# A change to a kernel

A Trainium2 kernel in raw Bass. Each change is traced through the code before it is run; then its result is given, and at the end why.

## The inputs

From the reference program:

~~~python
kernel_name = 'mk_gnn_ffn_d4_gnn_r16_f6a6ba'
~~~

The reference program's inputs, by name, type and shape:

~~~text
x: float32 [3125, 256]
src: int32 [50000]
dst: int32 [50000]
edge_weight: float32 [50000]
L0_ffn_Wg: float32 [256, 8]
L0_ffn_bg: float32 [8]
L0_ffn_bias: float32 [8]
L0_ffn_W1: float32 [8, 256, 512]
L0_ffn_b1: float32 [8, 512]
L0_ffn_W2: float32 [8, 512, 256]
L0_ffn_b2: float32 [8, 256]
L1_gnn_W1: float32 [256, 256]
L1_gnn_att_src1: float32 [1, 4, 64]
L1_gnn_att_dst1: float32 [1, 4, 64]
L1_gnn_b1: float32 [256]
L1_gnn_W2: float32 [256, 256]
L1_gnn_att_src2: float32 [1, 4, 64]
L1_gnn_att_dst2: float32 [1, 4, 64]
L1_gnn_b2: float32 [256]
L1_ffn_router_w: float32 [8, 256]
L1_ffn_w1: float32 [8, 256, 256]
L1_ffn_b1: float32 [8, 256]
L1_ffn_w2: float32 [8, 256, 256]
L1_ffn_b2: float32 [8, 256]
L2_gnn_W: float32 [256, 256]
L2_gnn_b: float32 [256]
L2_gnn_W1: float32 [256, 256]
L2_gnn_b1: float32 [256]
L2_gnn_W2: float32 [256, 256]
L2_gnn_b2: float32 [256]
L2_ffn_W_gat: float32 [256, 16]
L2_ffn_att_src: float32 [4, 4]
L2_ffn_att_dst: float32 [4, 4]
L2_ffn_b_gat: float32 [16]
L2_ffn_ln_gamma: float32 [16]
L2_ffn_ln_beta: float32 [16]
L2_ffn_W1: float32 [4, 256, 512]
L2_ffn_b1: float32 [4, 512]
L2_ffn_W2: float32 [4, 512, 256]
L2_ffn_b2: float32 [4, 256]
L2_ffn_edge_index: int32 [2, 65536]
L3_gnn_W1_l: float32 [256, 256]
L3_gnn_b1: float32 [256]
L3_gnn_W1_r: float32 [256, 256]
L3_gnn_W2_l: float32 [256, 256]
L3_gnn_b2: float32 [256]
L3_gnn_W2_r: float32 [256, 256]
L3_ffn_Wg: float32 [256, 8]
L3_ffn_bg: float32 [8]
L3_ffn_W1: float32 [8, 256, 1024]
L3_ffn_b1: float32 [8, 1024]
L3_ffn_W2: float32 [8, 1024, 256]
L3_ffn_b2: float32 [8, 256]
~~~

## The kernel

This version passes the check below. Parts that the changes do not touch are left out, as marked.

~~~python
import concourse.bass as bass
from concourse import mybir
from collections import namedtuple
from contextlib import ExitStack
F32 = mybir.dt.float32
F16 = mybir.dt.float16
I32 = mybir.dt.int32
U32 = mybir.dt.uint32
U16 = mybir.dt.uint16
ALU = mybir.AluOpType
ACT = mybir.ActivationFunctionType
AX = mybir.AxisListType.X
# ... lines 13 to 17 left out
P = 128
N = 3125
D = 256
KD = D // P
NT = -(-N // P)
NPAD = NT * P
# ... lines 24 to 26 left out
HEADS = 4
# ... lines 28 to 30 left out
GB = 4
# ... lines 32 to 34 left out
RING = 48
GUARD = 60.0
TT = 2 * P
EMAX = 8
# ... lines 39 to 52 left out
def program(nc, a, out):
    LA = Edges("by_src", 50000, 167, 2, False)
    LB = Edges("by_dst", 50000, 0, 0, False)
    LF = Edges("by_ffn_dst", 65536, 96, 1, True)
    TMAX = LF.tiles
    whole = ExitStack()
    with whole:
        scopes = [0]
        spent = []
        def scope(ctx):
# ... lines 63 to 68 left out
            def sb(name, shape, dt=F32):
                return ctx.enter_context(nc.sbuf_tensor(f"{name}_{n}", shape, dt))
            def pb(name, shape, dt=F32):
                return ctx.enter_context(nc.psum_tensor(f"{name}_{n}", shape, dt))
            def sem(name):
                s = nc.alloc_semaphore(f"{name}_{n}")
                ctx.callback(spent.append, s)
                return s
            return sb, pb, sem
        sb, _, sem = scope(whole)
        passed = sem("passed")
        def hold(eng, sem, value):
            eng.wait_ge(sem, value)
            eng.sem_inc(passed, 1)
        def linker(eng, sem, base=0):
# ... lines 84 to 92 left out
        X = sb("X", [P, NT + 1, D])
        ident = sb("ident", [P, P])
        iota_row = sb("iota_row", [P, P])
        before = sb("before", [P, P])
# ... lines 97 to 99 left out
        list_dram = {e.name: nc.dram_tensor(f"list_{e.name}", [e.rows, e.width], F32, kind="Internal").ap()
# ... lines 101 to 110 left out
        W1TAB = D + 1
        WGAT = D + HEADS
        WF = 16 + HEADS
        tab1 = [nc.dram_tensor(f"table_ones{i}", [NPAD, W1TAB], F32, kind="Internal").ap() for i in range(3)]
        tabg = [nc.dram_tensor(f"table_gat{i}", [NPAD, WGAT], F32, kind="Internal").ap() for i in range(2)]
        tabx = nc.dram_tensor("table_gcn", [NPAD, D], F32, kind="Internal").ap()
        tabf = nc.dram_tensor("table_ffn_gat", [NPAD, WF], F32, kind="Internal").ap()
        XD = nc.dram_tensor("rows_by_token", [NPAD, D], F32, kind="Internal").ap()
        YD = nc.dram_tensor("out_by_choice", [2 * NPAD + RT * TT, D], F32, kind="Internal").ap()
        kept = sb("kept", [P, EMAX, NT])
        XN = sb("XN", [P, NT, WGAT + HEADS])
# ... lines 122 to 131 left out
        wgt = {n: sb(f"w_{n}", [P, KD, w]) for n, w in shapes.items()}
        row = {n: sb(f"row_{n}", [P, w]) for n, w in (("gat2", D), ("gcn2", D), ("sage1", D), ("sage2", D), ("gatf", 16), ("gamma", 16), ("beta", 16),
# ... lines 134 to 175 left out
        def rank_scope(sb, pb, sem, e, psR, psT, psn, spare=None):
# ... lines 177 to 223 left out
            link(nc.vector.tensor_scalar(run[:, 0, :], v["psT"][0:NT, 0:C], 1.0 / MEMBER, None, ALU.mult))
# ... lines 225 to 286 left out
                m = nc.tensor.matmul(v["psT"][0:NT, 0:C], v["column"][:, b, :], v["mask"][:, b, :], start=(b == 0), stop=(b == NT - 1))
# ... lines 288 to 327 left out
        def join_quarters(link, e, room, bits, got, there, with_ids):
# ... lines 329 to 331 left out
            T = slice(0, e.tiles)
# ... lines 333 to 381 left out
        def unpack(link, e, room, pieces, HV, extra=None, with_ids=None):
# ... lines 383 to 385 left out
            T = slice(0, e.tiles)
# ... lines 387 to 398 left out
        def setup():
            with ExitStack() as ctx:
                sb, pb, sem = scope(ctx)
# ... lines 402 to 449 left out
                with nc.Block() as block:
# ... lines 451 to 486 left out
                    def _(pool):
                        tail = 50000 - whole_rows * LA.cols
                        nc.gpsimd.memset(key[LA.name][:, tail:], NT * P + P * 7).then_inc(pads, 1)
                        nc.gpsimd.memset(key[LB.name][:, tail:], NT * P + P * 7).then_inc(pads, 1)
# ... lines 491 to 502 left out
                        nc.gpsimd.memset(X[:, NT - 1:NT + 1, :].rearrange("p t d -> p (t d)"), 0.0).then_inc(own, 1)
                        nc.gpsimd.memset(eps[:, :], LN_EPS).then_inc(own, 1)
                        nc.gpsimd.memset(kept[:, :, :], 1.0).then_inc(own, 1)
                        pool.wait_ge(own, 3)
                        nc.gpsimd.memset(kept[:, :, 0:1], 0.0).then_inc(own, 1)
# ... lines 508 to 529 left out
                    def _(dve):
# ... lines 531 to 539 left out
                        for n, (e, dst) in enumerate(((LA, la), (LB, slot_of[LB.name]))):
                            def payload():
# ... lines 542 to 545 left out
                                if e is LA:
                                    link(nc.vector.tensor_copy(rec[:, :, 0], v["tk"][:, 0:BYP]))
                                    quarter_payload(link, v, ewi, parts)
                                    dve.sem_inc(split, 1)
# ... lines 550 to 559 left out
                            dve.sem_inc(spread, 1)
# ... lines 561 to 580 left out
                        join_quarters(link, LA, free[0], bits, [psV[:, k, 0:LA.tiles] for k in range(4)], there, lambda: dve.sem_inc(planed, 1))
# ... lines 582 to 584 left out
                        dve.sem_inc(ids_apart, 1)
# ... lines 586 to 588 left out
                    def _(act):
# ... lines 590 to 601 left out
                        for t in range(NT):
                            nc.scalar.activation(XN[:, t, 0:D], X[:, t, :], ACT.Copy, accum_out=total[:, t:t + 1]).then_inc(totalled, 1)
                        act.wait_ge(totalled, NT)
                        nc.scalar.activation(lower[:, :], total[:, :], ACT.Copy, scale=-1.0 / D).then_inc(lowered, 1)
                        act.wait_ge(lowered, 1)
                        for t in range(NT):
                            nc.scalar.activation(XN[:, t, 0:D], X[:, t, :], ACT.Identity, bias=lower[:, t:t + 1]).then_inc(centred, 1)
                        for t in range(NT):
# ... lines 610 to 612 left out
                            nc.scalar.activation(square[:, t % 2, :], XN[:, t, 0:D], ACT.Square, accum_out=squares[:, t:t + 1]).then_inc(squared, 1)
                        act.wait_ge(squared, NT)
                        nc.scalar.activation(sd[:, :], squares[:, :], ACT.Sqrt, bias=eps[:, 0:1], scale=1.0 / D).then_inc(rooted, 1)
                        act.wait_ge(scaling, 1)
                        for t in range(NT):
                            nc.scalar.activation(XN[:, t, 0:D], XN[:, t, 0:D], ACT.Copy, scale=rstd[:, t:t + 1]).then_inc(normed, 1)
# ... lines 619 to 655 left out
                        ids_by_tile(LA, apart, sel, psB).then_inc(ids_there, 1)
        setup()
        def by_tile(dram):
            return dram.rearrange("(t p) w -> p t w", p=P)
# ... lines 660 to 666 stand in the diff
                sb, pb, sem = scope(ctx)
                st, mv = sb("st", [P, 2, TG, 6]), sb("mv", [P, 2, TG, 2])
                sd, rstd = sb("sd", [P, 2, TG]), sb("rstd", [P, 2, TG])
# ... lines 670 to 676 stand in the diff
                    psL = pb("psL", [P, RL, 512])
                if small is not None:
                    sW, sn, sout, sbias = small
                    HALF = 13
                    psG = pb("psG", [P, 2, 512])
                folded = first is not None and first.hid is not None
                bias_out, bias_ready = sem("bias_out"), sem("bias_ready")
                if first is not None:
                    ats = sb("ats", [P, 4, KD, P])
                    psA = pb("psA", [P, 2, 512])
                    psY = pb("psY", [P, 2, 512])
                    if first.hid is not None:
                        hts = sb("hts", [P, 4, KD, P])
                        psH = pb("psH", [P, 4, P])
                if got is not None:
                    RING = 8
# ... lines 693 to 702 left out
                turned, copied, multd, kept = sem("turned"), sem("copied"), sem("multd"), sem("kept")
# ... lines 704 to 708 left out
                with nc.Block() as block:
                    if got is not None:
                        @block.sync
                        def _(sp):
# ... lines 713 to 716 left out
                            sp.wait_ge(stored, 16 * len(groups) * len(tables))
                    elif tables:
                        @block.sync
                        def _(sp):
                            for dram, src, w, when in tables:
                                for g, (t0, t1) in enumerate(groups):
                                    if when == "kept":
                                        sp.wait_ge(kept, t1)
                                    elif when == "small":
                                        sp.wait_ge(kept, 2)
# ... lines 727 to 729 left out
                            sp.wait_ge(stored, 16 * len(groups) * len(tables))
# ... lines 731 to 736 left out
                    def _(pe):
# ... lines 738 to 753 left out
                        def give(t):
# ... lines 755 to 762 left out
                            for k in range(KD):
                                m = nc.tensor.matmul(psY[:, t % 2, 0:D], src[:, t % 4, k, :], first.W[:, k, 0:D],
                                                     start=(k == 0), stop=(k == KD - 1))
                            m.then_inc(given, 1)
                        def turn_b(t):
                            pe.wait_ge(xs_ready, group_of[t] + 1)
                            if t >= RB:
                                pe.wait_ge(copied, t - RB + 1)
                            for k in range(KD):
                                m = nc.tensor.transpose(psT[:, t % RB, k * P:(k + 1) * P], rows(t)[:, k * P:(k + 1) * P], ident[:, :])
                            m.then_inc(turned, 1)
                        def mult_b(t):
                            pe.wait_ge(copied, t + 1)
                            if W is not None:
# ... lines 777 to 788 stand in the diff
                            for h in range(KD):
                                for k in range(KD):
                                    m = nc.tensor.matmul(psH[:, h, 0:1], first.hid[0][:, k, h * P:(h + 1) * P], first.col[:, k:k + 1],
                                                         start=(k == 0), stop=(k == KD - 1))
                            m.then_inc(bias_out, 1)
# ... lines 794 to 807 left out
                    def _(act):
# ... lines 809 to 812 left out
                        def copy_a(t):
# ... lines 814 to 816 left out
                            if first.col is None or folded:
                                nc.scalar.copy(ats[:, t % 4, :, :].rearrange("p k n -> p (k n)"), psA[:, t % 2, 0:D]).then_inc(copied_a, 1)
                            else:
                                for k in range(KD):
# ... lines 821 to 823 left out
                        def fire(t):
# ... lines 825 to 827 left out
                            if t >= 4:
                                act.wait_ge(given, t - 3)
                            for k in range(KD):
                                m = nc.scalar.activation(hts[:, t % 4, k, :], psH[:, k, :], ACT.Relu, bias=first.hid[1][:, k:k + 1])
# ... lines 832 to 854 stand in the diff
                        if ln and first is None:
                            root(0)
                        def store(g):
                            t0, t1 = groups[g]
                            for dram, src, w, when in tables:
                                if when == "kept":
                                    act.wait_ge(kept, t1)
# ... lines 862 to 881 left out
                        if att is not None:
                            act.wait_ge(scored, 1)
                            nc.scalar.activation(att.own[:, :, :], zo[:, :, :], ACT.Exp).then_inc(powered, 1)
                    @block.vector
                    def _(dve):
                        link = linker(dve, chain)
                        def widen(g):
                            t0, t1 = groups[g]
                            av = first.group(t0, t1)
                            nc.vector.tensor_tensor(av, av, first.scale[:, t0:t1].unsqueeze(2).to_broadcast([P, t1 - t0, D]), ALU.mult).then_inc(a_ready, 1)
# ... lines 892 to 909 left out
                        if degrees is not None:
                            link(nc.vector.tensor_scalar(deg[:, :], degrees, 0.0, None, ALU.is_gt))
                            nc.vector.tensor_scalar(safe[:, :], degrees, 2e-35, None, ALU.max).then_inc(safe_ready, 1)
                        if folded:
                            dve.wait_ge(bias_out, 1)
                            nc.vector.tensor_tensor(first.hid[1][:, :], first.hid[1][:, :], psH[:, 0:KD, 0], ALU.add).then_inc(bias_ready, 1)
                        if first is not None:
                            widen(0)
                        for g, (t0, t1) in enumerate(groups):
# ... lines 919 to 927 left out
                            if got is not None:
                                for t in range(t0, t1):
# ... lines 930 to 932 left out
                                    nc.vector.scalar_tensor_tensor(out=X[:, t, :], in0=land[:, t % RING, 1, :], scalar=GW[:, t, 1:2],
                                                                   in1=X[:, t, :], op0=ALU.mult, op1=ALU.add).then_inc(combined, 1)
# ... lines 935 to 953 left out
                        if small is not None:
                            dve.wait_ge(multd, NT)
                            for h in range(2):
# ... lines 957 to 965 left out
                                m.then_inc(kept, 1)
                            dve.wait_ge(kept, 2)
                        if att is not None:
                            if small is None:
                                dve.wait_ge(kept, NT)
                            c0 = width * att.c
# ... lines 972 to 980 left out
                            nc.vector.tensor_tensor(zo[:, :, :], zo[:, :, :], att.AD[:, :, HEADS:2 * HEADS], ALU.subtract).then_inc(scored, 1)
        def edge_sum(name, e, table, W, acc, begin, AD, c, each=None):
            with ExitStack() as ctx:
                sb, pb, sem = scope(ctx)
# ... lines 985 to 1003 left out
                with nc.Block() as block:
                    @block.scalar
                    def _(act):
                        def take_ids(i, k0):
# ... lines 1008 to 1013 left out
                            nc.scalar.copy(ids[:, k0 % DEEP, :], src).then_inc(ids_ready, 1)
                        def keep_turned(i, k0):
                            act.wait_ge(turned_s, k0 + 1 if i is None else i * DEEP + (k0 + 1))
                            nc.scalar.copy(St[:, k0 % GB, :, :].rearrange("p j n -> p (j n)"), psS[:, k0 % 2, :]).then_inc(turned_c, 1)
# ... lines 1018 to 1043 left out
                    def _(pool):
                        def gather(g):
                            for j in range(EG):
                                pool.indirect_dma_start(G[:, g, j, :], None, table,
                                                        bass.IndirectOffsetOnAxis(ids[:, g, j:j + 1], 0)).then_inc(gathered[g], 16)
# ... lines 1049 to 1055 left out
                    def _(pe):
# ... lines 1057 to 1069 left out
                        pe.sem_inc(summed, FREE)
                        pe.wait_ge(cleared, 1)
                        for j in range(EG):
                            nc.tensor.matmul(psM[:, j, 0:W], S[:, GB - 1, j, :], G[:, DEEP - 1, j, :], start=True, stop=True).then_inc(summed, 1)
# ... lines 1074 to 1079 left out
                        with pe.Fori(0, trips) as i:
                            for g in range(DEEP):
# ... lines 1082 to 1087 left out
                                for j in range(EG):
                                    pe.wait_ge(added, i * TRIP + (g * EG + j + 1 + EG))
                                    nc.tensor.matmul(psM[:, j, 0:W], S[:, g % GB, j, :], G[:, g, j, :], start=True, stop=True).then_inc(summed, 1)
                                fetch(i, g + 2, bl[g % GB * EG:(g % GB + 1) * EG])
                    @block.vector
                    def _(dve):
# ... lines 1094 to 1098 left out
                        def add_up(i, n0, b):
# ... lines 1100 to 1102 left out
                            nc.vector.tensor_tensor(ab, ab, psM[:, n0 % EG, 0:W], ALU.add).then_inc(added, 1)
# ... lines 1104 to 1119 left out
                        begin().then_inc(added, EG)
                        score(None, 0)
                        with dve.Fori(0, trips) as i:
                            for g in range(DEEP):
                                if g % GB == 0:
# ... lines 1125 to 1127 left out
                                    if each is not None:
                                        each(i * 2 + g // GB)
# ... lines 1130 to 1137 left out
                                for j in range(EG):
                                    make_s(i, g + AHEAD, j)
                        _, bl = nc.values_load_multi_w_load_instructions(
                            blk[e.name][0:1, e.tiles:e.tiles + EG], engines=[DVE], min_val=0, max_val=NT - 1,
# ... lines 1142 to 1148 stand in the diff
                sb, pb, sem = scope(ctx)
                ID, DL, WT = planes[e.name]
                ids = sb("ids", [P, GB, EG], I32)
                G = sb("G", [P, RING, W])
                S = sb("S", [P, GB, EG, P])
                psM = pb("psM", [P, EG, 512])
                flat = G[:, :, :].rearrange("p s w -> p (s w)")
                if job is not None:
                    HV = -(-job.e.tiles // 512)
                    HW = job.e.tiles // HV
# ... lines 1159 to 1165 left out
                    room = flat[:, 0:4 * job.e.tiles]
                    by_tile_too = job.e is not LF
                    if by_tile_too:
                        c0 = 4 * job.e.tiles
                        sel = flat[0:QUARTER, c0:c0 + 4 * job.e.whole].rearrange("p (c t) -> p c t", c=4)
                        c0 += 4 * job.e.whole
                        apart = flat[0:QUARTER, c0:c0 + 4 * P].rearrange("p (c n) -> p c n", c=4)
                ids_ready, s_ready = sem("ids_ready"), sem("s_ready")
                placed_p, placed_t, scaled, moved = sem("placed_p"), sem("placed_t"), sem("scaled"), sem("moved")
                sorted_all, unpacked = sem("sorted_all"), sem("unpacked")
                planed, turned_ids, ids_apart, ids_there = sem("planed"), sem("turned_ids"), sem("ids_apart"), sem("ids_there")
# ... lines 1177 to 1182 stand in the diff
                        sp.sem_inc(landed, GB)
                        if job is not None and job.extra is not None:
                            sp.dma_start(extra[:, :, :], job.extra.rearrange("(p t) r -> p t r", p=P)).then_inc(back, 16)
                            sp.wait_ge(back, 16)
                        with sp.Fori(0, TILES // GB) as i:
                            for g in range(GB):
                                sp.wait_ge(gathered[g], i * (16 * EG) + 16 * EG)
                                sp.sem_inc(landed, 1)
                        for k in range(TILES // GB * GB, TILES):
                            sp.wait_ge(gathered[k % GB], (k // GB + 1) * (16 * EG))
                            sp.sem_inc(landed, 1)
                    @block.scalar
                    def _(act):
                        def take_ids(i, k0):
# ... lines 1197 to 1199 left out
                            else:
                                act.wait_ge(summed, i * U + (k0 * EG + EG))
                                act.wait_ge(landed, i * GB + (k0 + 1))
                                src = tile_ids[e.name][:, bass.ds(i * U + k0 * EG, EG)]
                            nc.scalar.copy(ids[:, k0 % GB, :], src).then_inc(ids_ready, 1)
                        def pieces(n, ring):
                            act.wait_ge(placed_p, n + 1)
                            for k in range(2):
                                m = nc.scalar.activation(Pk[:, ring, k, :], Pp[:, ring, :], ACT.Copy, scale=job.piece(k, n))
                            m.then_inc(scaled, 1)
                        act.wait_ge(cleared, 1)
                        for k in range(AHEAD):
                            take_ids(None, k)
                        if job is not None:
                            for j in range(EG):
                                pieces(j, j)
                        with act.Fori(0, TILES // GB) as i:
                            for g in range(GB):
                                take_ids(i, g + AHEAD)
                                if job is not None:
                                    for j in range(EG):
                                        pieces(i * U + (g * EG + EG + j), (g + 1) % 2 * EG + j)
                        if job is not None:
                            with act.Fori(TILES // GB, PAIRS) as i:
                                for g in range(GB):
                                    for j in range(EG):
                                        pieces(i * U + (g * EG + EG + j), (g + 1) % 2 * EG + j)
                    @block.gpsimd
                    def _(pool):
                        def gather(k):
                            for j in range(EG):
                                pool.indirect_dma_start(G[:, k % RG * EG + j, :], None, table,
                                                        bass.IndirectOffsetOnAxis(ids[:, k % GB, j:j + 1], 0)).then_inc(gathered[k % GB], 16)
                        with pool.Fori(0, TILES // RG) as i:
                            for k in range(RG):
                                hold(pool, ids_ready, i * RG + (k + 1))
# ... lines 1236 to 1240 left out
                    def _(pe):
# ... lines 1242 to 1254 left out
                        def products(i, g, at, due):
                            pe.wait_ge(s_ready, i * GB + (g + 1))
                            pe.wait_ge(landed, due[g])
                            for j in range(EG):
# ... lines 1259 to 1261 left out
                                if job is not None:
                                    carry(i * U + (g * EG + j), g % 2 * EG + j)
                        pe.sem_inc(summed, FREE)
                        pe.wait_ge(cleared, 1)
                        if job is not None:
                            bracket(True)
                        for j in range(EG):
                            nc.tensor.matmul(psM[:, j, 0:W], S[:, GB - 1, j, :], G[:, (GB - 1) * EG + j, :], start=True, stop=True).then_inc(summed, 1)
                        with pe.Fori(0, PAIRS) as i:
                            _, at = nc.values_load_multi_w_load_instructions(
                                slot[e.name][0:1, bass.ds(i * U, U)], engines=[PE], min_val=0, max_val=RING - 1,
                                skip_runtime_bounds_check_because="a tile's number modulo the ring")
# ... lines 1274 to 1279 stand in the diff
                            bracket(False).then_inc(sorted_all, 1)
                            if by_tile_too:
                                pe.wait_ge(planed, 1)
                                turn_ids(job.e, psM[:, 0, :]).then_inc(turned_ids, 1)
                                pe.wait_ge(ids_apart, 1)
                                ids_by_tile(job.e, apart, sel, psM[:, 1, :]).then_inc(ids_there, 1)
                    @block.vector
                    def _(dve):
                        def make_s(i, k0, j):
                            t = slice(k0 * EG + j, k0 * EG + j + 1) if i is None else bass.ds(i * U + (k0 * EG + j), 1)
# ... lines 1290 to 1295 left out
                        def place(n, ring):
                            nc.vector.tensor_scalar(Pp[:, ring, :], iota16[:, 0:P], job.pos(n), None, ALU.is_equal).then_inc(placed_p, 1)
                            nc.vector.tensor_scalar(Ot[:, ring, :], iota16[:, 0:job.e.tiles], job.tile(n), None, ALU.is_equal).then_inc(placed_t, 1)
                        def add_up(i, n0, b):
# ... lines 1300 to 1302 left out
                            nc.vector.tensor_tensor(ab, ab, psM[:, n0 % EG, 0:W], ALU.add).then_inc(added, 1)
# ... lines 1304 to 1310 left out
                        begun = begin()
                        if begun is None:
                            dve.sem_inc(added, EG)
                        else:
                            begun.then_inc(added, EG)
                        if job is not None:
# ... lines 1317 to 1329 stand in the diff
                                    if job is not None:
                                        dve.wait_ge(moved, i * U + (g * EG + j + 1))
                                        place(i * U + (g * EG + EG + j), (g + 1) % 2 * EG + j)
                        _, bl = nc.values_load_multi_w_load_instructions(
                            blk[e.name][0:1, e.tiles:e.tiles + EG], engines=[DVE], min_val=0, max_val=NT - 1,
# ... lines 1335 to 1337 left out
                        if job is not None:
# ... lines 1339 to 1343 left out
                            unpack(link, job.e, room, [psV[:, k, :, 0:HW] for k in range(2)], HV, None if extra is None else extra[:, :, 0],
                                   (lambda: dve.sem_inc(planed, 1)) if by_tile_too else None)
                            if by_tile_too:
# ... lines 1347 to 1349 left out
                                dve.sem_inc(ids_apart, 1)
                                dve.wait_ge(ids_there, 1)
                                link(nc.vector.tensor_copy(tile_ids[job.e.name][:, 0:job.e.whole], psM[:, 1, 0:job.e.whole]))
        def route(E, ranks_lf=False, early=None, keep_rows=False):
            with ExitStack() as ctx:
                sb, pb, sem = scope(ctx)
# ... lines 1356 to 1387 left out
                if ranks_lf:
# ... lines 1389 to 1391 left out
                    ranked = rank_scope(sb, pb, sem, LF, [psR[:, r, :] for r in range(2)], psN, psC,
# ... lines 1393 to 1396 left out
                with nc.Block() as block:
# ... lines 1398 to 1491 left out
                    def _(act):
# ... lines 1493 to 1496 left out
                        for c in range(2):
                            act.wait_ge(tiled, c + 1)
                            nc.scalar.activation(token[:, c, :, 1, :], in_tile[:, c, :, :], ACT.Copy, scale=choice_lo[:, c:c + 1]).then_inc(low_set, 1)
# ... lines 1500 to 1524 left out
        def experts(name, E, Hd, func, w1, b1, w2, b2, sorts=False, resid=False):
            nh = Hd // P
            T = routed_tiles(E)
# ... lines 1528 to 1531 left out
            with ExitStack() as ctx:
                sb, pb, sem = scope(ctx)
# ... lines 1534 to 1537 left out
                small, held1_in, held2_in = sem("small"), sem("held1_in"), sem("held2_in")
# ... lines 1539 to 1562 left out
                psT = pb("psT", [P, 2, KD, TT])
# ... lines 1564 to 1580 left out
                with nc.Block() as block:
# ... lines 1582 to 1609 left out
                    def _(pool):
# ... lines 1611 to 1621 left out
                        each = LF.by_pool // T
# ... lines 1623 to 1754 left out
        def combine_out():
            RING = 8
            with ExitStack() as ctx:
                sb, _, sem = scope(ctx)
                got = sb("got", [P, RING, 2, D])
# ... lines 1760 to 1762 left out
                with nc.Block() as block:
                    @block.sync
                    def _(sp):
                        for t in range(NT):
                            if t >= RING:
                                sp.wait_ge(done, t - RING + 1)
                            sp.dma_start(got[:, t % RING, :, :], choices[:, t, :, :]).then_inc(there[t % RING], 16)
                    @block.vector
                    def _(dve):
                        link = linker(dve, chain)
                        for t in range(NT):
# ... lines 1774 to 1776 left out
                            nc.vector.scalar_tensor_tensor(out=X[:, t, :], in0=got[:, t % RING, 1, :], scalar=GW[:, t, 1:2],
                                                           in1=X[:, t, :], op0=ALU.mult, op1=ALU.add).then_inc(done, 1)
                    @block.scalar
                    def _(act):
                        full = NT - 1
                        for t0 in range(0, full, 4):
                            act.wait_ge(done, t0 + 4)
                            act.dma_start(out[t0 * P:(t0 + 4) * P, :].rearrange("(t p) d -> p t d", p=P), X[:, t0:t0 + 4, :]).then_inc(stored, 16)
                        act.wait_ge(done, NT)
                        act.dma_start(out[full * P:N, :], X[0:LAST, full, :]).then_inc(stored, 16)
# ... lines 1787 to 1789 left out
        def xn_row(t):
            return XN[:, t, 0:D]
        def tile_of(v, i):
            return v[:, bass.ds(i, 1), :].rearrange("p a d -> p (a d)")
        def add_to(v, w):
            return nc.vector.tensor_tensor(v, v, w, ALU.add)
        def zeros_in(acc, W):
            return lambda: nc.vector.memset(acc[:, :, 0:W], 0.0)
        def self_terms(TB, own, acc, c):
            def begin():
# ... lines 1800 to 1810 left out
        with ExitStack() as ctx:
            sb, pb, sem = scope(ctx)
            acc = XN
# ... lines 1814 to 1822 left out
        with ExitStack() as ctx:
            sb, pb, sem = scope(ctx)
            acc = sb("acc", [P, NT, WGAT])
# ... lines 1826 to 1829 left out
            def fold(link):
# ... lines 1831 to 1856 left out
            att = Att(XN, AD, own, 64)
            dense("gat1", SHORT_END, acc_row, got=True, fold=fold, W=(wgt["gat1"], WGAT + HEADS), into=table_row,
                  tables=[(tabg[0], XN, WGAT, "kept")], att=att)
            edge_sum("gat1", LB, tabg[0], WGAT, acc, self_terms(XN, own, acc, 64), AD, 64)
            dense("gat2", FIVES, acc_row, ln=False, fold=denominators, front=divided, col=column["gat1"], W=(wgt["gat2"], WGAT + HEADS),
                  into=table_row, tables=[(tabg[1], XN, WGAT, "kept")], att=att)
            edge_sum("gat2", LB, tabg[1], WGAT, acc, self_terms(XN, own, acc, 64), AD, 64,
                     each=lambda i: add_to(tile_of(X, i), row["gat2"][:, :]))
            dense("ffn1", FIVES, xn_row, fold=denominators, front=divided_into_x, small=(wgt["gate1"], 8, LG, []), tables=[(XD, XN, D, "rows")])
        experts("ffn1", 8, 256, ACT.Gelu, a["L1_ffn_w1"], a["L1_ffn_b1"], a["L1_ffn_w2"], a["L1_ffn_b2"], resid=True)
        with ExitStack() as ctx:
            sb, pb, sem = scope(ctx)
            acc = sb("acc", [P, NT, WF])
            TF = sb("TF", [P, NT, WF + HEADS])
# ... lines 1871 to 1874 left out
            tile_sum("gcn", LA, tabx, D, XN, lambda: None,
                     job=Job(LF, LF.by_pool, list_dram[LF.name][0:LF.slots, :]), each=lambda i: add_to(tile_of(X, i), row["gcn2"][:, :]))
            def to_x(t, ps):
                return nc.vector.tensor_tensor(X[:, t, :], X[:, t, :], ps, ALU.add)
            dense("gatf", FIVES, xn_row, first=First(xn_row, acc_group, DINV, column["gcn"], (wgt["gcn1"], column["gcn1"]), wgt["gcn2"], to_x, None),
                  small=(wgt["gatf"], WF + HEADS, TF, []), att=Att(TF, AD, own, 4), tables=[(XD, XN, D, "rows"), (tabf, TF, WF, "small")])
            edge_sum("gatf", LF, tabf, WF, acc, self_terms(TF, own, acc, 4), AD, 4)
            with ExitStack() as c3:
# ... lines 1883 to 1885 left out
                with nc.Block() as block:
                    @block.vector
                    def _(dve):
# ... lines 1889 to 1905 left out
                        link(nc.vector.tensor_tensor(s16, s16, row["gamma"][:, :].unsqueeze(1).to_broadcast(full), ALU.mult))
                        link(nc.vector.tensor_tensor(s16, s16, row["beta"][:, :].unsqueeze(1).to_broadcast(full), ALU.add))
# ... lines 1908 to 1910 left out
                    def _(act):
                        act.wait_ge(var_ready, 1)
                        nc.scalar.activation(var[:, :, :], var[:, :, :], ACT.Sqrt, bias=eps[:, 0:1], scale=1 / 16).then_inc(rooted, 1)
        sort_ffn_ctx.close()
        experts("ffn2", 4, 512, ACT.Gelu, a["L2_ffn_W1"], a["L2_ffn_b1"], a["L2_ffn_W2"], a["L2_ffn_b2"])
# ... lines 1916 to 1933 stand in the diff
                    return nc.vector.memset(acc[:, :, 0:W], 0.0)
                return begin
            def joined(link, t0, t1):
                for t in range(t0, t1):
                    m = nc.vector.scalar_tensor_tensor(out=XN[:, t, 0:D], in0=acc[:, t, 0:D], scalar=rdeg[:, t:t + 1], in1=TR[:, t, :],
                                                       op0=ALU.mult, op1=ALU.add)
                link(m)
                return nc.vector.tensor_scalar(XN[:, t0:t1, 0:D], XN[:, t0:t1, 0:D], 0.0, None, ALU.max)
            def joined_into_x(link, t0, t1):
                for t in range(t0, t1):
# ... lines 1944 to 1954 stand in the diff
def kernel(**inputs):
    import numpy as _np
    import concourse.bacc as _bacc
    from concourse.bass_utils import run_bass_kernel_spmd as _run
# ... lines 1959 to 1968 left out
~~~

## The check

Each version is built for the chip and then run in the instruction-level simulator with its race detector on. The run must end, and the outputs must be finite and agree with the reference within bounds. A version can fail by a data race, a semaphore race, a deadlock, NaN or inf, wrong values, a read of memory that it has not written, or a refusal by the build. The simulator fills memory that was never written with NaN and refuses most reads of bytes that still belong to an earlier tile.

## Change 1, to the kernel above

~~~diff
--- before.py
+++ after.py
@@ -660,7 +660,7 @@
         FIVES = [(t, t + TG) for t in range(0, NT, TG)]
         SHORT_END = [(0, 5), (5, 10), (10, 15), (15, 20), (20, 23), (23, 25)]
         def dense(name, groups, rows, ln=True, got=None, front=None, first=None, col=None, W=None, scale=None, into=None,
-                  small=None, tables=(), att=None, fold=None, degrees=None, also=None):
+                  small=None, tables=(), att=None, fold=None, degrees=None, hold=None):
             LAG = 9 if first is not None else 0
             width = HEADS
             with ExitStack() as ctx:
@@ -670,7 +670,8 @@
                 turns = W is not None or small is not None
                 if turns:
                     RB = 1 if first is not None and first.hid is not None else 2
-                    xts = sb("xts", [P, 4, KD, P])
+                    xts = sb("xts", [P, 4, KD, P]) if hold is None else hold
+                    XTS = 4 if hold is None else NT
                     psT = pb("psT", [P, RB, 512])
                 if W is not None:
                     RL = 3 if first is None else 2
@@ -777,12 +778,12 @@
                                 if t >= RL:
                                     pe.wait_ge(kept, t - RL + 1)
                                 for k in range(KD):
-                                    m = nc.tensor.matmul(psL[:, t % RL, 0:W[1]], xts[:, t % 4, k, :], W[0][:, k, 0:W[1]],
+                                    m = nc.tensor.matmul(psL[:, t % RL, 0:W[1]], xts[:, t % XTS, k, :], W[0][:, k, 0:W[1]],
                                                          start=(k == 0), stop=(k == KD - 1))
                             if small is not None:
                                 c0 = t % HALF * sn
                                 for k in range(KD):
-                                    m = nc.tensor.matmul(psG[:, t // HALF, c0:c0 + sn], xts[:, t % 4, k, :], sW[:, k, 0:sn],
+                                    m = nc.tensor.matmul(psG[:, t // HALF, c0:c0 + sn], xts[:, t % XTS, k, :], sW[:, k, 0:sn],
                                                          start=(k == 0), stop=(k == KD - 1))
                             m.then_inc(multd, 1)
                         if folded:
@@ -832,23 +833,19 @@
                             m.then_inc(fired, 1)
                         def copy_b(t):
                             act.wait_ge(turned, t + 1)
-                            if t >= 4:
-                                act.wait_ge(multd, t - 3)
+                            if t >= XTS:
+                                act.wait_ge(multd, t - XTS + 1)
                             if col is None:
-                                nc.scalar.copy(xts[:, t % 4, :, :].rearrange("p k n -> p (k n)"), psT[:, t % RB, 0:D]).then_inc(copied, 1)
+                                nc.scalar.copy(xts[:, t % XTS, :, :].rearrange("p k n -> p (k n)"), psT[:, t % RB, 0:D]).then_inc(copied, 1)
                             else:
                                 for k in range(KD):
-                                    m = nc.scalar.activation(xts[:, t % 4, k, :], psT[:, t % RB, k * P:(k + 1) * P], ACT.Relu,
+                                    m = nc.scalar.activation(xts[:, t % XTS, k, :], psT[:, t % RB, k * P:(k + 1) * P], ACT.Relu,
                                                              bias=col[:, k:k + 1])
                                 m.then_inc(copied, 1)
                         def keep(t):
                             act.wait_ge(multd, t + 1)
-                            if also is not None:
-                                nc.scalar.copy(into(t), psL[:, t % RL, 0:D])
-                                nc.scalar.copy(also(t), psL[:, t % RL, D:2 * D]).then_inc(kept, 1)
-                            else:
-                                nc.scalar.activation(into(t), psL[:, t % RL, 0:W[1]], ACT.Copy,
-                                                     scale=1.0 if scale is None else scale[:, t:t + 1]).then_inc(kept, 1)
+                            nc.scalar.activation(into(t), psL[:, t % RL, 0:W[1]], ACT.Copy,
+                                                 scale=1.0 if scale is None else scale[:, t:t + 1]).then_inc(kept, 1)
                         if degrees is not None:
                             act.wait_ge(safe_ready, 1)
                             nc.scalar.activation(safe[:, :], safe[:, :], ACT.Sqrt).then_inc(rooted, 1)
@@ -1142,7 +1139,7 @@
                             skip_runtime_bounds_check_because="the chip clamps the block to the last one")
                         for j in range(EG):
                             add_up(None, e.tiles + j, bl[j])
-        def tile_sum(name, e, table, W, acc, begin, job=None, each=None):
+        def tile_sum(name, e, table, W, acc, begin, job=None, each=None, later=None):
             PAIRS, TILES = e.tiles // U, e.whole // EG
             RG = RING // EG
             with ExitStack() as ctx:
@@ -1177,6 +1174,11 @@
                 gathered = [sem(f"gathered{g}") for g in range(GB)]
                 summed, added, cleared, landed = sem("summed"), sem("added"), sem("cleared"), sem("landed")
                 FREE = (GB - 1) * EG
+                if later is not None:
+                    rows_t, w_own = later
+                    psO = pb("psO", [P, 512])
+                    own_t = sb("own_t", [P, KD, P])
+                    own_copied, own_given, own_taken = sem("own_copied"), sem("own_given"), sem("own_taken")
                 with nc.Block() as block:
                     @block.sync
                     def _(sp):
@@ -1274,6 +1276,13 @@
                             _, due = nc.values_load_multi_w_load_instructions(
                                 groups_due[e.name][0:1, bass.ds(i * GB, GB)], engines=[PE], min_val=GB + 1, max_val=GB + TILES,
                                 skip_runtime_bounds_check_because="at least one group, at most all of them")
+                            if later is not None:
+                                pe.wait_ge(own_copied, i + 1)
+                                pe.wait_ge(own_taken, i + 1)
+                                for k in range(KD):
+                                    m = nc.tensor.matmul(psO[:, 0:D], own_t[:, k, :], w_own[:, k, :],
+                                                         start=(k == 0), stop=(k == KD - 1))
+                                m.then_inc(own_given, 1)
                             for g in range(GB):
                                 products(i, g, at, due)
                         if job is not None:
@@ -1317,13 +1326,18 @@
                             for j in range(EG):
                                 place(j, j)
                             dve.sem_inc(moved, EG)
+                        if later is not None:
+                            dve.sem_inc(own_taken, 1)
                         with dve.Fori(0, PAIRS) as i:
                             _, bl = nc.values_load_multi_w_load_instructions(
                                 blk[e.name][0:1, bass.ds(i * U, U)], engines=[DVE], min_val=0, max_val=NT - 1,
                                 skip_runtime_bounds_check_because="the chip clamps the block to the last one")
-                            if each is not None:
+                            if each is not None and later is None:
                                 each(i)
                             for g in range(GB):
+                                if g == 2 and later is not None:
+                                    dve.wait_ge(own_given, i + 2)
+                                    each(i, psO[:, 0:D]).then_inc(own_taken, 1)
                                 for j in range(EG):
                                     add_up(i, g * EG + j, bl[g * EG + j])
                                     make_s(i, g + AHEAD, j)
@@ -1916,18 +1930,17 @@
         with ExitStack() as ctx:
             sb, pb, sem = scope(ctx)
             TR = sb("TR", [P, NT + 1, D])
+            turned_rows = TR[:, :, :].rearrange("p t (k n) -> p t k n", k=KD)
             acc = XN
             rdeg = sb("rdeg", [P, NT])
             def in_degrees(link):
                 link(nc.vector.tensor_scalar(rdeg[:, :], acc[:, :, D], 1.0, None, ALU.max))
                 link(nc.vector.reciprocal(rdeg[:, :], rdeg[:, :]))
-            def own_row(t):
-                return TR[:, t, :]
-            def add_biases(i):
-                add_to(tile_of(TR, i), row["sage1"][:, :])
-                return add_to(tile_of(X, i), row["sage2"][:, :])
-            def add_own(i):
-                return add_to(tile_of(X, i), tile_of(TR, i))
+            def own_and_biases(i, product):
+                add_to(tile_of(X, i), row["sage2"][:, :])
+                return nc.vector.tensor_tensor(tile_of(TR, i), product, row["sage1"][:, :], ALU.add)
+            def own_into_x(i, product):
+                return add_to(tile_of(X, i), product)
             def zeros_beside(acc, W):
                 def begin():
                     nc.vector.memset(TR[:, NT, :], 0.0)
@@ -1944,11 +1957,13 @@
                     m = nc.vector.scalar_tensor_tensor(out=X[:, t, :], in0=acc[:, t, 0:D], scalar=rdeg[:, t:t + 1], in1=X[:, t, :],
                                                        op0=ALU.mult, op1=ALU.add)
                 return m
-            dense("sage1", SHORT_END, xn_row, got=True, W=(wgt["sage1"], 2 * D), into=own_row, also=xn_row, tables=[(tab1[1], XN, D, "kept")])
-            tile_sum("sage1", LB, tab1[1], W1TAB, acc, zeros_beside(acc, W1TAB), each=add_biases)
+            dense("sage1", SHORT_END, xn_row, got=True, W=(wgt["sage1"][:, :, D:2 * D], D), into=xn_row, hold=turned_rows, tables=[(tab1[1], XN, D, "kept")])
+            tile_sum("sage1", LB, tab1[1], W1TAB, acc, zeros_beside(acc, W1TAB), each=own_and_biases,
+                     later=(turned_rows, wgt["sage1"][:, :, 0:D]))
             dense("sage2", FIVES, xn_row, ln=False, fold=in_degrees, front=joined,
-                  W=(wgt["sage2"], 2 * D), into=own_row, also=xn_row, tables=[(tab1[2], XN, D, "kept")])
-            tile_sum("sage2", LB, tab1[2], W1TAB, acc, zeros_in(acc, W1TAB), each=add_own)
+                  W=(wgt["sage2"][:, :, D:2 * D], D), into=xn_row, hold=turned_rows, tables=[(tab1[2], XN, D, "kept")])
+            tile_sum("sage2", LB, tab1[2], W1TAB, acc, zeros_in(acc, W1TAB), each=own_into_x,
+                     later=(turned_rows, wgt["sage2"][:, :, 0:D]))
             dense("ffn3", FIVES, xn_row, fold=in_degrees, front=joined_into_x, small=(wgt["gate3"], 8, LG, [row["gate3"][:, :]]), tables=[(XD, XN, D, "rows")])
         experts("ffn3", 8, 1024, ACT.Gelu, a["L3_ffn_W1"], a["L3_ffn_b1"], a["L3_ffn_W2"], a["L3_ffn_b2"])
         combine_out()
~~~

### Trace

1. Hunks in diff order.
 - `dense` signature: `also` becomes `hold=None`.
 - `dense` buffers: `xts` is either a new 4-slot tile or `hold`, with `XTS` = 4 or NT.
 - `mult_b`: index `t % XTS` in the `psL` and `psG` matmuls.
 - `copy_b`: the wait is now `t >= XTS` on `multd`, and the slot is `t % XTS`. `keep`: the two-copy branch goes.
 - `tile_sum` signature: `later=None`.
 - `tile_sum` buffers: `rows_t, w_own`, `psO` (one bank), `own_t` [P, KD, P], semaphores `own_copied`, `own_given`, `own_taken`.
 - PE loop: waits on `own_copied` and `own_taken`, KD matmuls into `psO`, `own_given` +1.
 - DVE: `own_taken` +1 before the loop; `each(i)` moves to g == 2 after a wait on `own_given`.
 - sage scope: `turned_rows` view of TR, new `own_and_biases` and `own_into_x`.
 - Calls: `W` is the second half of each sage weight, `into=xn_row`, `hold=turned_rows`, `later=(turned_rows, first half)`.

2. `hold` as a parameter hides the outer function `hold(eng, sem, value)` inside `dense`. Does `dense` call that function? The printed lines of `dense` use only `sp.wait_ge`, `pe.wait_ge`, `act.wait_ge` and `dve.wait_ge`; several of its lines are left out, so this rests on the printed ones. No failure follows from them.

3. `xts` in `hold` form. `TR` is [P, 26, 256]; `turned_rows` is [P, 26, 2, 128]. With XTS = 25, t = 0 writes slot 0, t = 12 slot 12, t = 24 slot 24; no slot is reused, so the guard `t >= XTS` never fires and none is needed. `mult_b(t)` waits `copied >= t + 1` before reading slot t. With `hold` None, XTS = 4 gives `multd >= t - 3`, as the old code had. Both forms order their accesses.

4. TR read by `joined` against `copy_b` in sage2. DVE reads `TR[:, t, :]` in the group's `front`; PE's `turn_b` waits `xs_ready >= group_of[t] + 1`, and ACT's `copy_b` waits `turned >= t + 1`. The overwrite of TR row t thus comes after DVE's read through PE, provided the left-out `xs_ready` increment sits on the front's last instruction.

5. `keep` now copies `psL[:, t % RL, 0:W[1]]` with W[1] = 256 and scale 1.0 into XN row t. `turn_b(t)` has read XN row t before `turned`, which `copied` and `multd` follow. The table DMA still waits on `kept >= t1`. The weight slice `wgt["sage1"][:, :, D:2 * D]` is 256 columns, one bank of 512 fp32 at most. Legal.

6. Operands of the PE addition in `tile_sum`. `psO[:, 0:D]` takes fp32 from TensorE and is read by VectorE as the only PSUM input of a `tensor_tensor`; the Trainium skill's PSUM page allows one such input. The stationary operand is `own_t[:, k, :]`, SBUF fp32, 128 columns. Who writes `own_t`? The hunks contain its allocation and the matmul read, and nothing else. `rows_t` is unpacked and never used again in any hunk. Lines left out are common to both versions and cannot name `own_t`, which this change introduces. The hunk offsets agree: the buffer hunk runs at -1177/+1174 and adds 5, giving +2; the PE hunk is -1274/+1276 and adds 7, giving +9; the DVE hunk is -1317/+1326. So no hunk stands in between at the ACT block, old lines 1194 to 1226.

7. `own_copied`. PE at trip 0 executes `pe.wait_ge(own_copied, i + 1)`, that is >= 1. Increments: the name occurs in the `sem("own_copied")` line and in this wait only. The ACT loop of `tile_sum` reads `take_ids(i, g + AHEAD)` and the `pieces` calls, which increment `ids_ready` and `scaled`. The DVE additions increment `own_taken`. Nothing raises `own_copied`; it starts at 0 and stays there. PE halts at trip 0, before its first `psO` matmul, in sage1's `tile_sum`.

8. What follows from that halt. DVE trip 0 performs g = 0 and g = 1, whose `add_up` may take the pre-summed credits; at g == 2 it waits `own_given >= 2`. PE never issues a product for this trip, so `summed` stops too. DVE, ACT (`act.wait_ge(summed, ...)`) and the Pool gathers stop behind it. No printed wait has another source to free PE.

9. Is the count wrong even apart from `own_copied`? Suppose it were met. PE trip 0: `own_taken >= 1` holds from `dve.sem_inc(own_taken, 1)`, so `own_given` becomes 1. DVE trip 0 needs `own_given >= i + 2` = 2. PE trip 1 needs `own_taken >= 2`, which only DVE's trip 0 `each(...)` supplies. DVE waits for PE's second product and PE waits for DVE's first take: a cycle at the first trip. The last trip would want PAIRS + 1 products out of PAIRS. No product precedes the PE loop in the printed additions that would shift the count by one. A second, independent hang.

10. Remaining places. `own_and_biases` writes TR tile i after reading `psO`, and `own_taken` rides on that last instruction, so the reuse of `psO` would be ordered. For a trip i = 25, `zeros_beside` memsets `TR[:, NT, :]`, so that row is written. `own_t` adds 1 KiB per partition and `psO` one bank beside EG banks of `psM`; the sage calls carry no `job`. The value of EG is left out, so the bank total cannot be formed. In other `tile_sum` calls `later` is None and `each is not None and later is None` keeps the old path.

11. Weighing. The read of the unwritten `own_t` cannot be reached, since its matmul stands behind a wait that nothing meets. The unmet `own_copied`, with the `own_given >= i + 2` cycle behind it, stops every schedule at the first trip of sage1's `tile_sum`. The forecast is a deadlock, with small room left for a refusal by the build before that point.

Verdict before the run: it deadlocks (chance of passing: 3 in 100).

### Result

The version deadlocked.

~~~text
DeadlockException: Deadlock detected!
simulate(): machine quiescent with 5 timeline(s) still parked — deadlock:
  The program has branches, so an instruction said to be still to come may never run.
  Core 0: PE is stuck at I-20817 (EventSemaphore, just before kernel.py:1283): own_copied_28 (Sem204) is 0 and must be >= 1. Nothing found on this core adds to it under that name.
  Core 0: ACT is stuck at I-20487 (RegisterAlu, just before kernel.py:1206): summed_28 (Sem200) is 16 and must be >= 20. PE I-20833 (Matmult, kernel.py:1262) would add 1, but comes 7 instructions after I-20817, where PE is stuck; 15 more instructions would add to it.
  Core 0: DVE is stuck at I-21139 (RegisterAlu, just before kernel.py:1312): summed_28 (Sem200) is 16 and must be >= 17. PE I-20833 (Matmult, kernel.py:1262) would add 1, but comes 7 instructions after I-20817, where PE is stuck; 15 more instructions would add to it.
  Core 0: SP is stuck at I-20439 (EventSemaphore): gathered0_28 (Sem166) is 64 and must be >= 128. PL I-20533 (DMACopy, kernel.py:1233) adds 16 on each pass of its loop, and PL is stuck in that loop at I-20594; 15 more instructions would add to it.
  Core 0: PL is stuck at I-20594 (EventSemaphore, just before kernel.py:1233): ids_ready_28 (Sem177) is 4 and must be >= 5. ACT I-20476 (TensorCopy, kernel.py:1206) adds 1 on each pass of its loop, and ACT is stuck in that loop at I-20487; 3 more instructions would add to it.
~~~

## Trying a fix

Steps 6, 7 and 9 found it: `own_copied_28` is 0 on PE's line because ACT never fills `own_t`, and `own_given` lacks a first credit. The other four lines follow. ACT must supply copies for all PAIRS trips, past TILES // GB, plus that credit.

~~~diff
--- before.py
+++ after.py
@@ -1216,5 +1216,13 @@
                             for j in range(EG):
                                 pieces(j, j)
+                        def copy_own(i):
+                            act.wait_ge(own_given, i + 1)
+                            nc.scalar.copy(own_t[:, :, :].rearrange("p k n -> p (k n)"),
+                                           rows_t[:, bass.ds(i, 1), :, :].rearrange("p a k n -> p (a k n)")).then_inc(own_copied, 1)
+                        if later is not None:
+                            act.sem_inc(own_given, 1)
                         with act.Fori(0, TILES // GB) as i:
+                            if later is not None:
+                                copy_own(i)
                             for g in range(GB):
                                 take_ids(i, g + AHEAD)
@@ -1222,7 +1230,9 @@
                                     for j in range(EG):
                                         pieces(i * U + (g * EG + EG + j), (g + 1) % 2 * EG + j)
-                        if job is not None:
+                        if job is not None or later is not None:
                             with act.Fori(TILES // GB, PAIRS) as i:
-                                for g in range(GB):
+                                if later is not None:
+                                    copy_own(i)
+                                for g in range(GB if job is not None else 0):
                                     for j in range(EG):
                                         pieces(i * U + (g * EG + EG + j), (g + 1) % 2 * EG + j)
~~~

With one credit, ACT's wait for `i + 1` orders each copy after the previous product, and DVE's `i + 2` means the product of its own trip. `own_taken` orders reuse of `psO`. The copy stands before `take_ids`, so it waits on nothing later in its trip. The second loop serves the last trips. Remaining risks are the four-dimensional dynamic view, the unprinted bounds of PAIRS, and a fault so far hidden behind this halt. Chance of passing: 86 in 100.

The patched version passed the check.

The run confirms the ACT copy, the loop for the last trips and the first credit together; no part of the three ran alone, and the patched version was not run on a chip. The patch cures the fault: the data arrives with the count, and no check is loosened. Nothing of the change is given up; ACT's ids for a trip now stand behind its copy. That PAIRS exceeds TILES // GB rests on left-out lines.

## Why change 1 failed

The rule comes from the code and the message: a semaphore wait never ends when no instruction adds the missing count, or when every one that would add it stands behind that same wait. `own_copied` is the first case; the cycle on `own_given` is the second, though no run reached it. Before the change `dense` had already stored these products in `TR`, and `each(i)` worked on them there, so `tile_sum` needed no product from PE for them. A chip would hang too; the Trainium skill's page on hangs lists unsatisfiable semaphore waits as a cause.

The trace in hindsight. The real cause was reached. Steps 6 and 7 decided it, with the hunk offsets as the check on the left-out lines.

Step 8 is false in having DVE trip 0 perform g = 1 and then wait at `own_given >= 2`. The message has DVE needing `summed` >= 17 with 16 there. `summed` begins at FREE plus EG priming products, (GB - 1) * EG + EG = 4 * 4 = 16 if EG is 4, as the message's 16 fits, so 17 is one more than PE can reach before its loop. The message's line 1312 likely belongs to the addition in `add_up`; if each `add_up` takes one count, the EG priming products pay for g = 0 and DVE stops at the start of g = 1. The line with that wait is left out, so the group is inferred.

Step 9's cycle is right by the code. The patched version keeps `i + 2` and breaks the cycle with one credit from ACT.

Step 2's doubt on the shadowed `hold` and step 4's on `xs_ready` rested on left-out lines; the patched version keeps both and passes.

To carry over. When a change adds a wait on a new semaphore and a read of a new buffer, find the instruction that raises the one and fills the other, then run the first trip of each loop that passes the buffer round to see that the counts can start.
